# A change to a kernel

A Trainium2 kernel in Tile for eight cores. Each change is traced through the code before it is run; then its result is given, and at the end why.

## The inputs

From the reference program:

~~~python
kernel_name = 'mk_adj_preln_d1_adj_512_03c6d8'
_drawn_inputs = setup_float32
def setup_float32(seed: int = 0):
    np.random.seed(seed)
    _w = jnp.asarray
    def _rec_inputs():
        import jax
        import jax.numpy as jnp
        _gk = jax.random.key(0)
        x = 7.34e-05 + 1 * jax.random.normal(jax.random.fold_in(_gk, 1), (16, 1024, 512), jnp.float32)
        _w = (1.0 + jnp.arange(1024, dtype=jnp.float32)) ** -0.5
        _w = _w / _w.mean()
        _pij = jnp.clip(0.015625 * _w[:, None] * _w[None, :], 0.0, 1.0)
        _a = jax.random.uniform(jax.random.fold_in(_gk, 2), (1024, 1024)) < _pij
        _a = jnp.logical_or(_a, jnp.swapaxes(_a, -1, -2))
        _a = jnp.logical_or(_a, jnp.eye(1024, dtype=bool))
        _af = _a.astype(jnp.float32)
        adj = _af
        return x, adj
    x, adj = _rec_inputs()
    def _L0_gnn_setup():
        import jax, jax.numpy as jnp
        import numpy as np
        B, N, D, H = (16, 1025, 512, 8)
        LN_EPS = 1e-05
        def _make_mask(key, n):
            n_proto = n - 1
            adj = jax.random.bernoulli(key, 0.03, (n_proto, n_proto)).astype(jnp.float32)
            adj = jnp.clip(adj + adj.T + jnp.eye(n_proto, dtype=jnp.float32), 0.0, 1.0)
            mask = jnp.zeros((n, n), dtype=jnp.float32)
            mask = mask.at[0, :].set(1.0).at[:, 0].set(1.0)
            mask = mask.at[1:, 1:].set(adj)
            return mask
        key = jax.random.key(0)
        ks = jax.random.split(key, 7)
        s = 1.0 / np.sqrt(D)
        return {'x': jax.random.normal(ks[0], (B, N, D), dtype=jnp.float32), 'w_qkv': jax.random.uniform(ks[1], (D, 3 * D), dtype=jnp.float32, minval=-s, maxval=s), 'w_proj': jax.random.uniform(ks[2], (D, D), dtype=jnp.float32, minval=-s, maxval=s), 'b_proj': jnp.zeros((D,), dtype=jnp.float32), 'ln_gamma': jnp.ones((D,), dtype=jnp.float32), 'ln_beta': jnp.zeros((D,), dtype=jnp.float32), 'attn_mask': _make_mask(ks[3], N)}
    _L0_gnn_all = _L0_gnn_setup()
    _L0_gnn_in = {k: v for k, v in _L0_gnn_all.items() if k in ('w_qkv', 'w_proj', 'b_proj', 'ln_gamma', 'ln_beta', )}
    del _L0_gnn_all
    return {
        "x": x,
        "adj": adj,
        "L0_gnn_w_qkv": _L0_gnn_in["w_qkv"],
        "L0_gnn_w_proj": _L0_gnn_in["w_proj"],
        "L0_gnn_b_proj": _L0_gnn_in["b_proj"],
        "L0_gnn_ln_gamma": _L0_gnn_in["ln_gamma"],
        "L0_gnn_ln_beta": _L0_gnn_in["ln_beta"],
    }
def setup_float32(seed=0):
    import zlib
    import numpy as np
    out = dict(_drawn_inputs(seed))
    spreads = {'L0_gnn_b_proj': (0.0, 0.1), 'L0_gnn_ln_gamma': (1.0, 0.2), 'L0_gnn_ln_beta': (0.0, 0.1)}
    factors = {}
    for name, (base, spread) in spreads.items():
        noise = np.random.default_rng([zlib.crc32(name.encode()), seed]).standard_normal(out[name].shape)
        drawn = base * np.exp(spread * noise) if base else spread * noise
        out[name] = jnp.asarray(drawn.astype(out[name].dtype))
    for name, factor in factors.items():
        out[name] = (out[name] * factor).astype(out[name].dtype)
    return out
def setup_inputs():
    return {k: jnp.asarray(v).astype(jnp.bfloat16) for k, v in setup_float32(0).items()}
~~~

## The kernel

This version passes the check below. Parts that the changes do not touch are left out, as marked.

~~~python
from contextlib import ExitStack
import concourse.bass as bass
import concourse.tile as tile
from concourse import mybir
from concourse.kernels.custom_comms.mesh import tile_mesh_allgather_device
from concourse.libnrt import ArmIdentity
from concourse.replica_groups import get_dma_mask_from_physical
BF = mybir.dt.bfloat16
F32 = mybir.dt.float32
I32 = mybir.dt.int32
U8 = mybir.dt.uint8
ALU = mybir.AluOpType
ACTF = mybir.ActivationFunctionType
ET = mybir.EngineType
P = 128
N = 1024
D = 512
H = 8
NB = 2
EPS = 1e-5
PREFIX = "L0_gnn_"
CHUNKS = [(0, 0, 512), (0, 512, 512), (1, 0, 256), (1, 256, 256), (1, 512, 128), (1, 640, 128), (1, 768, 128), (1, 896, 128)]
LAT = 150
QLEAD = -8
VLEAD = -1
GS = 1
EARLY = 0
WARM = 11
LNT = 0
PK0 = 2
PKL = 2
PST = 4
PST2 = 2
POOL_MT = (0, 1, 2, 3)
ORDER = (0, 4, 1, 5, 2, 6, 3, 7)
BUFS = dict(T=3, r=2, P=22, E=6, z=3, o=4, z2=3, osb4=2, osb2=2, osb1=4, ot=3)
def input_shard_spec():
    cores = ("core_a", "core_b", "hbm")
    return {"x": (cores, None, None), "adj": (None, cores)}
class Buf:
    def __init__(self, tag, make):
        self.tag, self.make, self.users, self.t = tag, make, [], None
class Task:
    def __init__(self, key, opts, emit, deps=(), allocs=(), uses=(), score=False):
        self.key, self.opts, self.emit, self.score = key, opts, emit, score
        self.allocs = list(allocs)
        self.deps = [d for d in deps if d is not None]
        for b in uses:
            b.users.append(self)
        self.end = self.start = self.eng = None
        self.lag = 0
def plan(tasks, bufs, pre):
# ... lines 53 to 55 left out
    order, ready, outs, left = [], [], {}, {}
# ... lines 57 to 68 left out
    t = 0
    def slot(tag, ahead=0):
        r = ring.setdefault(tag, [])
        i = len(r) + ahead - bufs.get(tag, 1)
# ... lines 73 to 82 left out
    def ready_at(k):
        m = k.base
        for b in k.allocs:
            a = slot(b.tag)
            if a is None:
                return None
            m = max(m, a + LAT)
        return m
    while ready:
        progress = True
        while progress:
# ... lines 94 to 102 left out
            for k in cands:
# ... lines 104 to 107 left out
                if e == "PE":
                    if k.score and not scoring:
# ... lines 110 to 115 left out
                        others = any(c is not k and not c.score and c.opts[0][0] == "PE" for c in cands)
                        if nxt is None and (others or free["ACT"] > t + 300):
                            continue
                    if not k.score and scoring and any(c.score for c in cands):
# ... lines 120 to 131 left out
                order.append(k)
                ready.remove(k)
                for c in outs.get(id(k), ()):
                    own = len(c.opts) == 1 and e == c.opts[0][0]
                    c.base = max(c.base, k.end + k.lag + (0 if k.score and c.score else 60 if own else LAT))
                    left[id(c)] -= 1
                    if not left[id(c)]:
                        ready.append(c)
                progress = True
        nxt = [f for f in free.values() if f > t]
        for k in ready:
            a = ready_at(k)
            if a is not None and a > t:
                nxt.append(a)
        if not nxt:
            if len(order) < len(tasks):
                raise RuntimeError("plan stuck")
            break
        t = min(nxt)
    return order
def careful(tc, ins, out):
# ... lines 153 to 156 left out
    with ExitStack() as es:
        const = es.enter_context(tc.sbuf_pool(name="f_const", bufs=1))
        work = es.enter_context(tc.sbuf_pool(name="f_work", bufs=2))
        dram = es.enter_context(tc.tile_pool(name="f_dram", bufs=1, space=bass.MemoryType.DRAM))
        ps_s = es.enter_context(tc.psum_pool(name="f_ps_s", bufs=2))
        ps_r = es.enter_context(tc.psum_pool(name="f_ps_r", bufs=1))
        mine = dram.tile([NB * N, D], BF, name="f_mine", addr_space="Local")
        every = dram.tile([8, NB * N, D], BF, name="f_every", addr_space="Local")
        adj_mine = dram.tile([N, P], BF, name="f_adj_mine", addr_space="Local")
        adj_all = dram.tile([8, N, P], BF, name="f_adj_all", addr_space="Local")
        nc.sync.dma_start(out=adj_mine[:], in_=adj[:, :])
        tile_mesh_allgather_device(tc, adj_all[:], adj_mine[:], replica_groups=[list(range(8))])
        ident = const.tile([P, P], BF, name="f_ident")
        nc.gpsimd.memset(ident[:], 1.0)
        nc.gpsimd.affine_select(out=ident[:], in_=ident[:], compare_op=ALU.is_equal, fill=0.0, base=0,
                                pattern=[[-1, P]], channel_multiplier=1)
        mhalf = const.tile([P, 1], F32, name="f_mhalf")
        nc.gpsimd.memset(mhalf[:], -0.5)
        wqkv = const.tile([P, 4, 3 * D], BF, name="f_wqkv")
        nc.sync.dma_start(out=wqkv[:], in_=w_qkv[:, :].rearrange("(k p) e -> p k e", p=P))
        wp = const.tile([P, 4, D], BF, name="f_wp")
        nc.sync.dma_start(out=wp[:], in_=w_proj[:, :].rearrange("(k p) e -> p k e", p=P))
        bb, gb, be = (const.tile([P, D], BF, name=f"f_vec{i}") for i in range(3))
        for t, v in zip((bb, gb, be), vin):
            nc.sync.dma_start(out=t[:], in_=v[None, :].to_broadcast([P, D]))
        def normalise(dst, src):
            st = work.tile([P, 6], F32, name="f_st", tag="f_st")
            mv = work.tile([P, 2], F32, name="f_mv", tag="f_mv")
            rs = work.tile([P, 1], F32, name="f_rs", tag="f_rs")
            nc.vector.bn_stats(out=st[:], in_=src)
            nc.vector.bn_aggr(out=mv[:], in_=st[:])
            nc.gpsimd.tensor_scalar(out=rs[:], in0=mv[:, 1:2], scalar1=EPS, scalar2=None, op0=ALU.add)
            nc.gpsimd.tensor_tensor(out=rs[:], in0=rs[:], in1=mhalf[:], op=ALU.pow)
            nc.vector.tensor_scalar(out=dst, in0=src, scalar1=mv[:, 0:1], scalar2=rs[:], op0=ALU.subtract, op1=ALU.mult)
        def flip(dst, src, n):
            for k in range(0, n, 4):
                pt = ps_r.tile([P, 4, P], BF, name="f_pt", tag="f_pt")
                for j in range(4):
                    nc.tensor.transpose(pt[:, j, :], src[:, (k + j) * P:(k + j + 1) * P], ident[:])
                nc.scalar.copy(out=dst[:, k:k + 4, :], in_=pt[:])
        for b in range(NB):
            hT = const.tile([P, 4, N], BF, name="f_hT", tag="f_hT")
            qT = const.tile([64, H, N], BF, name="f_qT", tag="f_qT")
            kT = const.tile([64, H, N], BF, name="f_kT", tag="f_kT")
            vt = const.tile([P, 8, D], BF, name="f_vt", tag="f_vt")
            for t in range(8):
                xt = work.tile([P, D], BF, name="f_x", tag="f_x")
                nc.sync.dma_start(out=xt[:], in_=x[b, t * P:(t + 1) * P, :])
                z = work.tile([P, D], BF, name="f_z", tag="f_z")
# ... lines 206 to 208 left out
            for h in range(H):
                for i, dst in ((0, qT), (1, kT)):
                    for half in range(2):
                        ps = ps_r.tile([P, 512], F32, name="f_psq", tag="f_ps")
                        c = i * D + h * 64
                        for k in range(4):
                            nc.tensor.matmul(ps[0:64, :], lhsT=wqkv[:, k, c:c + 64], rhs=hT[:, k, half * 512:half * 512 + 512],
                                             start=(k == 0), stop=(k == 3))
                        nc.vector.tensor_copy(out=dst[:, h, half * 512:half * 512 + 512], in_=ps[0:64, :])
            for t in range(8):
                ps = ps_r.tile([P, 512], F32, name="f_psv", tag="f_ps")
# ... lines 220 to 223 left out
            for t in range(8):
                ar = work.tile([P, N], BF, name="f_adj", tag="f_adj")
                nc.sync.dma_start(out=ar[:].rearrange("p (r c) -> p r c", r=8), in_=adj_all[:, t * P:(t + 1) * P, :].rearrange("r p c -> p r c"))
                drop = work.tile([P, N], F32, name="f_drop", tag="f_drop")
                nc.vector.tensor_scalar(out=drop[:], in0=ar[:], scalar1=0.0, scalar2=-3e38, op0=ALU.is_equal, op1=ALU.mult)
                osb = work.tile([P, D], BF, name="f_osb", tag="f_osb")
                for h in range(H):
                    S = ps_s.tile([P, N], F32, name="f_S", tag="f_S")
# ... lines 232 to 234 left out
                    sm = work.tile([P, N], F32, name="f_sm", tag="f_sm")
                    nc.vector.tensor_tensor(out=sm[:], in0=S[:], in1=drop[:], op=ALU.add)
                    mx = work.tile([P, 1], F32, name="f_mx", tag="f_mx")
                    nc.vector.tensor_reduce(out=mx[:], in_=sm[:], axis=mybir.AxisListType.X, op=ALU.max)
                    nc.vector.tensor_scalar(out=mx[:], in0=mx[:], scalar1=-0.125, scalar2=None, op0=ALU.mult)
                    pr = work.tile([P, N], BF, name="f_pr", tag="f_pr")
                    tot = work.tile([P, 1], F32, name="f_tot", tag="f_tot")
                    nc.scalar.activation(out=pr[:], in_=sm[:], func=ACTF.Exp, scale=0.125, bias=mx[:], accum_out=tot[:])
                    nc.vector.reciprocal(out=tot[:], in_=tot[:])
                    prT = work.tile([P, 8, P], BF, name="f_prT", tag="f_prT")
                    flip(prT, pr, 8)
                    po = ps_r.tile([P, 512], F32, name="f_po", tag="f_ps")
# ... lines 247 to 251 left out
                ot = work.tile([P, 4, P], BF, name="f_ot", tag="f_ot")
                flip(ot, osb, 4)
                ps = ps_r.tile([P, 512], F32, name="f_psp", tag="f_ps")
                for k in range(4):
                    nc.tensor.matmul(ps[:], lhsT=ot[:, k, :], rhs=wp[:, k, :], start=(k == 0), stop=(k == 3))
                o = work.tile([P, D], BF, name="f_o", tag="f_o")
                nc.vector.tensor_tensor(out=o[:], in0=ps[:], in1=bb[:], op=ALU.add)
                z = work.tile([P, D], BF, name="f_z2", tag="f_z")
                normalise(z[:], o[:])
                xt = work.tile([P, D], BF, name="f_x2", tag="f_x")
# ... lines 262 to 266 left out
                nc.sync.dma_start(out=mine[b * N + t * P:b * N + (t + 1) * P, :], in_=z[:])
        tile_mesh_allgather_device(tc, every[:], mine[:], replica_groups=[list(range(8))])
        for r in range(8):
            for b in range(NB):
                nc.sync.dma_start(out=out[2 * r + b, :, :], in_=every[r, b * N:(b + 1) * N, :])
def kernel(tc, ins, outs):
# ... lines 273 to 276 left out
    out = outs[0]
    place = {}
    for k in range(512):
        a = ArmIdentity(k, n=512)
        place[(k // 128, a.logical)] = a.pa
    def route(k, arm, rank):
        base = arm.logical - arm.logical % 8
        src, dst = place[(k // 128, base + rank)], place[(k // 128, base)]
        return dst, get_dma_mask_from_physical(src.phys, dst.phys)
    outer = ExitStack()
    keep = outer.enter_context(tc.sbuf_pool(name="keep", bufs=1))
    with ExitStack() as es:
        const = es.enter_context(tc.sbuf_pool(name="const", bufs=1))
        work = es.enter_context(tc.sbuf_pool(name="work", bufs=2))
        small = es.enter_context(tc.sbuf_pool(name="small", bufs=6))
        dram = es.enter_context(tc.tile_pool(name="dram", bufs=1, space=bass.MemoryType.DRAM))
        ps_s = es.enter_context(tc.psum_pool(name="ps_s", bufs=BUFS["T"]))
        ps_r = es.enter_context(tc.psum_pool(name="ps_r", bufs=BUFS["r"]))
        pieces = [(ci, j, min(nn, 256)) for ci, (_, _, nn) in enumerate(CHUNKS) for j in range(0, nn, 256)]
        land = [dram.tile([8, rows, D], BF, name=f"land{i}", addr_space="Local") for i, (_, _, rows) in enumerate(pieces)]
        flags = keep.tile([P, 8, 1], F32, name="flags")
        verdict = keep.tile([P, 1], I32, name="verdict")
        maskT = [const.tile([P, 8, 512], I32, name=f"maskT{g}") for g in range(2)]
        maskb = const.tile([P, 8, 512], U8, name="maskb")
        cc = es.enter_context(
            tc.collective(replica_groups=[list(range(8))], shared_outs=[z[:] for z in land] + [flags[:]] + [maskb[:], maskT[1][:]],
                          sems=len(pieces) + 3)
        )
        es.enter_context(tc.manual_schedule(engines={ET.PE, ET.Activation, ET.DVE, ET.Pool, ET.SP}))
        engs = {"PE": nc.tensor, "ACT": nc.scalar, "DVE": nc.vector, "POOL": nc.gpsimd, "SP": nc.sync}
        tasks = []
        def task(*a, **k):
            t = Task(*a, **k)
            tasks.append(t)
            return t
        def wbuf(tag, shape, dt=BF):
            return Buf(tag, lambda: work.tile(shape, dt, name=tag, tag=tag, bufs=BUFS[tag]))
        def rbuf(shape, dt=F32):
            return Buf("r", lambda: ps_r.tile(shape, dt, name="r", tag="r"))
        def cbuf(tag, shape):
            return Buf(tag, lambda: const.tile(shape, BF, name=tag, tag=tag))
        def arrival(ns):
            k = Task(0, [], None)
            k.end = ns
            return k
        ident = const.tile([P, P], BF, name="ident")
        nc.gpsimd.memset(ident[:], 1.0)
        nc.gpsimd.affine_select(
            out=ident[:], in_=ident[:], compare_op=ALU.is_equal, fill=0.0, base=0,
            pattern=[[-1, P]], channel_multiplier=1,
        )
        pid = nc.gpsimd.partition_id()
        kinds = const.tile([P, 8, 2], F32, name="kinds")
        keepv = const.tile([P, 2], F32, name="keepv")
        for r in range(8):
            nc.gpsimd.memset(kinds[:, r, 0:1], 1.0 if r in POOL_MT else -1.0)
            nc.gpsimd.memset(kinds[:, r, 1:2], -1.0 if r in POOL_MT else 1.0)
        nc.gpsimd.tensor_copy(out=keepv[:], in_=kinds[:, bass.ds(pid, 1), :].rearrange("p a b -> p (a b)"))
        idle = work.tile([P, 512], BF, name="idle", tag="z2", bufs=BUFS["z2"])
        nc.vector.memset(idle[:], 0.0)
        warm = ps_s.tile([P, 512], F32, name="T", tag="T")
        for _ in range(WARM):
            nc.tensor.matmul(warm[:], lhsT=idle[:, 0:P], rhs=idle[:], start=True, stop=True)
        mhalf = const.tile([P, 4], F32, name="mhalf")
        nc.gpsimd.memset(mhalf[:], -0.5)
        xs, xin = [[], []], [[], []]
        def load_x(b, q, eng, ns):
            t = const.tile([P, 2, D], BF, name=f"x{b}_{q}")
            eng.dma_start(out=t[:], in_=x[b, 256 * q:256 * q + 256, :].rearrange("(t p) d -> p t d", p=P))
            xs[b] += [t[:, 0, :], t[:, 1, :]]
            a = arrival(ns)
            xin[b] += [a, a]
        wq, win = {}, {}
        def load_w(i, h, eng, ns):
            t = const.tile([P, 4, 256], BF, name=f"w{i}{h}")
            eng.dma_start(out=t[:], in_=w_qkv[:, i * D + h * 256:i * D + h * 256 + 256].rearrange("(k p) e -> p k e", p=P))
            for c in range(2):
                wq[(i, 2 * h + c)] = t[:, :, c * P:(c + 1) * P]
                win[(i, 2 * h + c)] = arrival(ns)
        wp = const.tile([P, 4, D], BF, name="wp")
# ... lines 357 to 377 left out
        for nm, v in (("bb", b_proj), ("gb", gamma), ("be", beta)):
            t = const.tile([P, D], BF, name=nm)
# ... lines 380 to 387 left out
        wpin = arrival(20000)
        units, stream = [], []
        turns = [(ci, p) for ci in range(len(CHUNKS)) for p in range(4)]
        for ci, p in turns:
            b, n0, nn = CHUNKS[ci]
            g = 512 // nn
            last = ci == len(CHUNKS) - 1
            mts = (0, 1, 4, 5, 2, 3, 6, 7) if last else {1: ORDER, 2: (0, 1, 4, 5, 2, 3, 6, 7), 4: tuple(range(8))}[g]
            u = dict(ci=ci, b=b, n0=n0, nn=nn, p=p, P={}, first=len(stream))
            stream += [(u, list(mts[i:i + g])) for i in range(0, 8, g)]
            u["last"] = len(stream) - 1
            units.append(u)
        def need(b, p, half):
            return min(u["first"] for u in units if u["b"] == b and u["p"] == p and (u["n0"] >= 512) == (half == 1))
        hT = [Buf("hT0", lambda: const.tile([P, 4, N], BF, name="hT0", tag="hT0")), cbuf("hT1", [P, 4, N])]
        vt = [const.tile([P, 8, H, 65], BF, name=f"v{b}") for b in range(NB)]
        for b in range(NB):
            nc.gpsimd.memset(vt[b][:, :, :, 64:65], 1.0)
        def rstd(dst, var, n):
            ve = small.tile([P, n], F32, name="ve", tag=f"ve{n}")
            nc.gpsimd.tensor_scalar(out=ve[:], in0=var, scalar1=EPS, scalar2=None, op0=ALU.add)
            nc.gpsimd.tensor_tensor(out=dst, in0=ve[:], in1=mhalf[:, 0:n], op=ALU.pow)
        def copy(e, dst, src):
            if e == "ACT":
                nc.scalar.copy(out=dst, in_=src)
            else:
                nc.vector.tensor_copy(out=dst, in_=src)
        hin = {}
        lnst = {}
        ACT_STATS = ((0, 2),)
        EV = -1000
        def ln(b, t, key):
            q = (b, t // 2)
            if q in ACT_STATS:
                if t % 2 == 0:
                    return
                def sums(e):
                    lnst[q] = [const.tile([P, 2], F32, name=f"{nm}{b}_{t}") for nm in ("sm", "nm", "sq", "rs")]
                    for i in range(2):
                        nc.scalar.activation(out=wp[:, 0, :], in_=xs[b][t - 1 + i], func=ACTF.Copy, accum_out=lnst[q][0][:, i:i + 1])
                def mean(e):
                    nc.gpsimd.tensor_scalar(out=lnst[q][1][:], in0=lnst[q][0][:], scalar1=-1.0 / D, scalar2=None, op0=ALU.mult)
                def squares(e):
                    for i in range(2):
                        nc.scalar.activation(out=wp[:, 0, :], in_=xs[b][t - 1 + i], func=ACTF.Square,
                                             bias=lnst[q][1][:, i:i + 1], accum_out=lnst[q][2][:, i:i + 1])
                    while late_loads:
                        late_loads.pop(0)()
                def rs_(e):
                    ve = small.tile([P, 2], F32, name="ve", tag="ve2")
                    nc.gpsimd.tensor_scalar(out=ve[:], in0=lnst[q][2][:], scalar1=1.0 / D, scalar2=EPS, op0=ALU.mult, op1=ALU.add)
                    nc.gpsimd.tensor_tensor(out=lnst[q][3][:], in0=ve[:], in1=mhalf[:, 0:2], op=ALU.pow)
                s1 = task(key - 50, [("ACT", 1280)], sums, deps=[xin[b][t]])
                s2 = task(key - 50, [("POOL", 200)], mean, deps=[s1])
                s3 = task(key - 50, [("ACT", 1480)], squares, deps=[s2])
                r = task(key - 50, [("POOL", 950)], rs_, deps=[s3])
            else:
                def stats(e):
                    lnst[q] = (small.tile([P, 2, 6], F32, name="st", tag="st"),
                               small.tile([P, 2, 2], F32, name="mv", tag="mv"),
                               small.tile([P, 2], F32, name="rs", tag="rs"))
                    st, mv, rs = lnst[q]
                    for i in range(2):
                        nc.vector.bn_stats(out=st[:, i, :], in_=xs[b][t - 1 + i])
                    for i in range(2):
                        nc.vector.bn_aggr(out=mv[:, i, :], in_=st[:, i, :])
                if t % 2 == 0:
                    return
                s = task(key, [("DVE", 1400)], stats, deps=[xin[b][t]])
                def rs_(e):
                    rstd(lnst[q][2][:], lnst[q][1][:, :, 1], 2)
                r = task(key - 50, [("POOL", 950)], rs_, deps=[s])
            for tt in (t - 1, t):
                zb, pb = wbuf("z", [P, D]), rbuf([P, 4, P], BF)
                if b == 0 and tt >= LNT:
                    pb = Buf("T", lambda: ps_s.tile([P, 4, P], BF, name="T", tag="T"))
                def app(e, tt=tt, zb=zb):
                    if q in ACT_STATS:
                        nc.vector.tensor_scalar(
                            out=zb.t[:], in0=xs[b][tt], scalar1=lnst[q][1][:, tt % 2:tt % 2 + 1],
                            scalar2=lnst[q][3][:, tt % 2:tt % 2 + 1], op0=ALU.add, op1=ALU.mult)
                        return
                    st, mv, rs = lnst[q]
                    nc.vector.tensor_scalar(
                        out=zb.t[:], in0=xs[b][tt], scalar1=mv[:, tt % 2, 0:1], scalar2=rs[:, tt % 2:tt % 2 + 1],
                        op0=ALU.subtract, op1=ALU.mult)
                def tr(e, zb=zb, pb=pb):
                    for k in range(4):
                        nc.tensor.transpose(pb.t[:, k, :], zb.t[:, k * P:(k + 1) * P], ident[:])
                def ev(e, tt=tt, pb=pb):
                    dst = hT[b].t[:, :, tt * P:(tt + 1) * P]
                    if e == "ACT":
                        nc.scalar.activation(out=dst, in_=pb.t[:], func=ACTF.Relu)
                    else:
                        nc.vector.tensor_scalar(out=dst, in0=pb.t[:], scalar1=0.0, scalar2=None, op0=ALU.max)
                z = task(key - 20, [("DVE", 330)], app, deps=[r], allocs=[zb])
                x_ = task(key, [("PE", 430 if b == 0 else 270)], tr, deps=[z], allocs=[pb], uses=[zb])
                hin[(b, tt)] = task(EV + key, [("ACT", 480), ("DVE", 350)], ev, deps=[x_, hin.get((b, 0))],
                                    allocs=[hT[b]] if tt == 0 else [], uses=[pb])
                def xb(e, tt=tt):
                    engs[e].tensor_tensor(out=xs[b][tt], in0=xs[b][tt], in1=be[:], op=ALU.add)
                hin[("x", b, tt)] = task(need(b, 3, 0) + tt, [("POOL", 1110), ("DVE", 340)], xb, deps=[z, vin])
        d1 = need(1, 0, 0)
        for t in range(8):
# ... lines 492 to 494 left out
        def nz(e):
            nc.vector.tensor_scalar(out=adjl.t[:], in0=adjl.t[:], scalar1=0.0, scalar2=None, op0=ALU.is_equal)
        binary = task(-190, [("DVE", 330)], nz, deps=[adjin], uses=[adjl])
        mrd = []
        pb = rbuf([P, 8, P], BF)
        def mtr(e, pb=pb):
            for j in range(8):
                nc.tensor.transpose(pb.t[:, j, :], adjl.t[:, j, :], ident[:])
        turned = task(-400, [("PE", 540)], mtr, deps=[binary], allocs=[pb], uses=[adjl])
        for g in range(2):
            mb = wbuf("P", [P, 512], I32 if g else U8)
            got = maskT[1] if g else maskb
            def mev(e, g=g, mb=mb, pb=pb):
                src = pb.t[:, :, 64 * g:64 * g + 64]
                dst = mb.t[:].rearrange("p (a j) -> p j a", j=8)
                if g:
                    nc.scalar.activation(out=dst, in_=src, func=ACTF.Identity, scale=keepv[:, 1:2], bias=keepv[:, 0:1])
                else:
                    nc.scalar.activation(out=dst, in_=src, func=ACTF.Copy, scale=-1.0, bias=1.0)
            def mbc(e, g=g, mb=mb, got=got):
                sem = cc.sems[len(pieces) + 1 + g]
                cc.remote_dma_broadcast_einops(got[:], mb.t[:], remote_sem=sem,
                                               repeat="R p f -> S p R f")
                cc.wait_inc(sem, 16, acquire=[got[:]])
            a = task(-240 + g, [("ACT", 660 if g else 480)], mev, deps=[turned], allocs=[mb], uses=[pb])
            a = task(-300 + g, [("POOL", 1000)], mbc, deps=[a, vin if g else None], uses=[mb])
            a.lag = 13000 if g else 5000
            mrd.append(a)
        mrd = {1: [mrd[1]] * 8, 0: [mrd[0]] * 8}
        for mt in range(8):
            def wid(e, mt=mt):
                one = 1.0 if mt in POOL_MT else -1.0
                if e == "ACT":
                    nc.scalar.activation(out=maskT[0][:, mt, :], in_=maskb[:, mt, :], func=ACTF.Copy, scale=one)
                else:
                    engs[e].tensor_scalar(out=maskT[0][:, mt, :], in0=maskb[:, mt, :], scalar1=one, scalar2=None, op0=ALU.mult)
            mrd[0][mt] = task(ORDER.index(mt) - 2, [("DVE", 600), ("ACT", 480)], wid, deps=[mrd[0][mt]])
        qk, qkb = {}, {}
        for b in range(NB):
            for p in range(4):
                for which, half in ((1, 0), (0, 0), (1, 1), (0, 1)):
# ... lines 536 to 538 left out
                    def mm(e, b=b, p=p, which=which, half=half, pb=pb):
                        for k in range(4):
                            nc.tensor.matmul(pb.t[:], lhsT=wq[(which, p)][:, k, :],
                                             rhs=hT[b].t[:, k, half * 512:half * 512 + 512], start=(k == 0), stop=(k == 3))
                    def ev(e, pb=pb, ob=ob):
                        copy(e, ob.t[:], pb.t[:])
                    if (b, half) == (0, 0) and p < EARLY:
                        pb.tag, pb.make = "T", lambda: ps_s.tile([P, 512], F32, name="T", tag="T")
                        a = None
                        for c in range(2):
                            def part(e, c=c, p=p, which=which, pb=pb):
                                for k in range(4):
                                    nc.tensor.matmul(pb.t[:, c * 256:c * 256 + 256], lhsT=wq[(which, p)][:, k, :],
                                                     rhs=hT[0].t[:, k, c * 256:c * 256 + 256], start=(k == 0), stop=(k == 3))
                            a = task(key - 50, [("PE", 640)], part, deps=[win[(which, p)], a] + [hin[(0, 2 * c + i)] for i in range(2)],
                                     allocs=[] if c else [pb], uses=[hT[0]])
                    else:
                        a = task(key, [("PE", 1060)], mm, deps=[win[(which, p)]] + [hin[(b, 4 * half + i)] for i in range(4)],
                                 allocs=[pb], uses=[hT[b]])
                    qk[(b, p, which, half)] = task(EV + key, [("DVE", 620), ("ACT", 480)], ev, deps=[a], allocs=[ob], uses=[pb])
                    qkb[(b, p, which, half)] = ob
        vrd = {}
        for b in range(NB):
            for p in range(4):
                for g in range(2):
                    pb = rbuf([P, 4, P])
                    key = need(b, p, 0) + VLEAD + 2 * g
                    def mm(e, b=b, p=p, g=g, pb=pb):
                        for i in range(4):
                            for k in range(4):
                                nc.tensor.matmul(pb.t[:, i, :], lhsT=hT[b].t[:, k, (4 * g + i) * P:(4 * g + i + 1) * P],
                                                 rhs=wq[(2, p)][:, k, :], start=(k == 0), stop=(k == 3))
                    def ev(e, b=b, p=p, g=g, pb=pb):
                        copy(e, vt[b][:, 4 * g:4 * g + 4, 2 * p:2 * p + 2, 0:64],
                             pb.t[:].rearrange("p m (h d) -> p m h d", h=2))
                    a = task(key, [("PE", 1060)], mm, deps=[win[(2, p)]] + [hin[(b, 4 * g + i)] for i in range(4)],
                             allocs=[pb], uses=[hT[b]])
                    vrd[(b, p, g)] = task(EV + key, [("DVE", 620), ("ACT", 480)], ev, deps=[a], uses=[pb])
        prev = None
        for s, (u, mts) in enumerate(stream):
            b, n0, nn, p, ci = u["b"], u["n0"], u["nn"], u["p"], u["ci"]
            g, qh = len(mts), n0 // 512
            T = Buf("T", lambda: ps_s.tile([P, 2, 512], F32, name="T", tag="T"))
            E, Pt = wbuf("E", [P, 512, 2]), wbuf("P", [P, 512, 2])
            khs = sorted({mt // 4 for mt in mts})
            def sc(e, b=b, p=p, n0=n0, nn=nn, qh=qh, mts=mts, T=T):
                qb = qkb[(b, p, 0, qh)].t
                for i, mt in enumerate(mts):
                    kb = qkb[(b, p, 1, mt // 4)].t
                    mo = (mt % 4) * P
                    for a in range(2):
                        r = slice(64 * a, 64 * a + 64)
                        nc.tensor.matmul(T.t[:, a, i * nn:(i + 1) * nn], lhsT=kb[r, mo:mo + P],
                                         rhs=qb[r, n0 % 512:n0 % 512 + nn], start=True, stop=True)
            def ex(e, T=T, E=E):
                nc.scalar.activation(out=E.t[:].rearrange("p n a -> p a n"), in_=T.t[:], func=ACTF.Exp, scale=0.125)
            prev = task(s, [("PE", 270)], sc, deps=[prev, qk[(b, p, 0, qh)]] + [qk[(b, p, 1, h)] for h in khs],
                        allocs=[T], uses=[qkb[(b, p, 0, qh)]] + [qkb[(b, p, 1, h)] for h in khs], score=True)
            x_ = task(s, [("ACT", 905)], ex, deps=[prev], allocs=[E], uses=[T])
            runs = []
            for i, mt in enumerate(mts):
                if runs and (mt in POOL_MT) == runs[-1][2]:
                    runs[-1][1] = i + 1
                else:
                    runs.append([i, i + 1, mt in POOL_MT])
            for ri, (i0, i1, pl) in enumerate(runs):
                def mk(e, E=E, Pt=Pt, i0=i0, i1=i1, pl=pl, mts=mts, n0=n0, nn=nn):
                    w = slice(i0 * nn, i1 * nn)
                    o_, i_ = (z.t[:].rearrange("p n a -> p (n a)").bitcast(I32)[:, w] for z in (Pt, E))
                    m = maskT[n0 // 512][:, mts[i0]:mts[i0] + i1 - i0, n0 % 512:n0 % 512 + nn]
                    if i1 - i0 == 1:
                        m = m[:, 0, :]
                    else:
                        o_, i_ = (z.rearrange("p (g n) -> p g n", n=nn) for z in (o_, i_))
                    engs[e].tensor_tensor(out=o_, in0=i_, in1=m, op=ALU.mult if pl else ALU.bitwise_and)
                n = (i1 - i0) * nn
                mtask = task(s - (40 if ci == len(CHUNKS) - 1 else 0), [("POOL", 100 + 2 * n)] if pl else [("DVE", 70 + 1.05 * n)], mk,
                             deps=[x_, u["P"][mts[0]][2] if ri else None] + [mrd[qh][mt] for mt in mts[i0:i1]], allocs=[Pt] if ri == 0 else [], uses=[E])
                for i in range(i0, i1):
                    u["P"][mts[i]] = (Pt, i * nn, mtask)
        recips = const.tile([P, NB, 8, H], F32, name="recips")
        ones = const.tile([P, P], BF, name="ones")
        nc.gpsimd.memset(ones[:], 1.0)
        allnorms = []
        for ci, (b, n0, nn) in enumerate(CHUNKS):
            nt = nn // P
            us = [u for u in units if u["ci"] == ci]
            osb = wbuf(f"osb{nt}", [P, nt, D])
            ysb = osb
            norms = []
            for u in us:
                for hs in ((0, 1),) if nt < 4 else ((0,), (1,)):
                    pb = rbuf([P, 512])
                    nh, h0 = len(hs), 2 * u["p"] + hs[0]
                    key = u["last"] + 2
                    def av(e, u=u, hs=hs, pb=pb, b=b, nt=nt):
                        for t in range(nt):
                            for j, a in enumerate(hs):
                                c = 65 * (t * len(hs) + j)
                                for i, mt in enumerate(ORDER):
                                    Pt, off, _ = u["P"][mt]
                                    nc.tensor.matmul(pb.t[:, c:c + 65],
                                                     lhsT=Pt.t[:, off + t * P:off + (t + 1) * P, a],
                                                     rhs=vt[b][:, mt, 2 * u["p"] + a, :], start=(i == 0), stop=(i == 7))
                    def nm(e, h0=h0, nh=nh, pb=pb, nt=nt, osb=osb, b=b, n0=n0):
                        o4 = pb.t[:, 0:65 * nt * nh].rearrange("p (t h e) -> p t h e", t=nt, h=nh)
                        r = recips[:, b, n0 // P:n0 // P + nt, h0:h0 + nh]
                        nc.vector.reciprocal(out=r, in_=o4[:, :, :, 64])
                        dst = osb.t[:, 0:nt, h0 * 64:(h0 + nh) * 64].rearrange("p t (h e) -> p t h e", h=nh)
                        nc.vector.tensor_tensor(out=dst, in0=o4[:, :, :, 0:64],
                                                in1=r[:, :, :, None].to_broadcast([P, nt, nh, 64]), op=ALU.mult)
                    x_ = task(key, [("PE", 270 * nt * nh)], av,
                              deps=[u["P"][m][2] for m in range(8)] + [vrd[(b, u["p"], g)] for g in range(2)],
                              allocs=[pb], uses=list({id(u["P"][m][0]): u["P"][m][0] for m in range(8)}.values()))
                    norms.append(task(EV + key, [("DVE", 280 + 70 * nt * nh)], nm, deps=[x_] + norms[:1],
                                      allocs=[osb] if not norms else [], uses=[pb]))
            allnorms += norms
            ys = []
            for t in range(nt):
                pb, ot, pc, ob, z2 = rbuf([P, 4, P], BF), wbuf("ot", [P, 4, P]), rbuf([P, 512]), wbuf("o", [P, D]), wbuf("z2", [P, D])
                key = us[-1]["last"] + (2 + PST * t if nn == 512 else (PK0 if ci < 4 else PKL) + PST2 * t)
                sm = {}
                def pa(e, t=t, pb=pb, osb=osb):
                    for k in range(4):
                        nc.tensor.transpose(pb.t[:, k, :], osb.t[:, t, k * P:(k + 1) * P], ident[:])
                def pae(e, pb=pb, ot=ot):
                    copy(e, ot.t[:], pb.t[:])
                def pp(e, ot=ot, pc=pc):
                    for k in range(4):
                        nc.tensor.matmul(pc.t[:], lhsT=ot.t[:, k, :], rhs=wp[:, k, :], start=(k == 0), stop=(k == 3))
                def po(e, pc=pc, ob=ob):
                    nc.vector.tensor_tensor(out=ob.t[:], in0=pc.t[:], in1=bb[:], op=ALU.add)
                def st(e, ob=ob, sm=sm):
                    sm["st"] = small.tile([P, 6], F32, name="st2", tag="st2")
                    sm["mv"] = small.tile([P, 2], F32, name="mv2", tag="mv2")
                    sm["rs"] = small.tile([P, 1], F32, name="rs2", tag="rs2")
                    nc.vector.bn_stats(out=sm["st"][:], in_=ob.t[:])
                    nc.vector.bn_aggr(out=sm["mv"][:], in_=sm["st"][:])
                def rs(e, sm=sm):
                    rstd(sm["rs"][:], sm["mv"][:, 1:2], 1)
                    sm["nm"] = small.tile([P, 1], F32, name="nm2", tag="nm2")
                    nc.gpsimd.tensor_scalar(out=sm["nm"][:], in0=sm["mv"][:, 0:1], scalar1=sm["rs"][:], scalar2=-1.0,
                                            op0=ALU.mult, op1=ALU.mult)
                def zz(e, ob=ob, z2=z2, sm=sm):
                    if e == "ACT":
                        nc.scalar.activation(out=z2.t[:], in_=ob.t[:], func=ACTF.Identity, scale=sm["rs"][:], bias=sm["nm"][:])
                    else:
                        nc.vector.tensor_scalar(out=z2.t[:], in0=ob.t[:], scalar1=sm["rs"][:], scalar2=sm["nm"][:],
                                                op0=ALU.mult, op1=ALU.add)
                def zg(e, z2=z2):
                    nc.vector.tensor_tensor(out=z2.t[:], in0=z2.t[:], in1=gb[:], op=ALU.mult)
                def ox(e, ob=ob, b=b, i=n0 // P + t):
                    engs[e].tensor_tensor(out=ob.t[:], in0=ob.t[:], in1=xs[b][i], op=ALU.add)
                def yy(e, t=t, ob=ob, z2=z2, ysb=ysb):
                    engs[e].tensor_tensor(out=ysb.t[:, t, :], in0=z2.t[:], in1=ob.t[:], op=ALU.add)
                if ci == len(CHUNKS) - 1:
                    X = Buf("T", lambda: ps_s.tile([P, 4, P], BF, name="T", tag="T"))
                    Y = Buf("T", lambda: ps_s.tile([P, 512], F32, name="T", tag="T"))
                    w = None
                    for k0, k1 in ((0, 3), (3, 4)):
                        def pa2(e, k0=k0, k1=k1):
                            for k in range(k0, k1):
                                nc.tensor.transpose(X.t[:, k, :], osb.t[:, 0, k * P:(k + 1) * P], ident[:])
                        def pae2(e, k0=k0, k1=k1):
                            copy(e, ot.t[:, k0:k1, :], X.t[:, k0:k1, :])
                        def pp2(e, k0=k0, k1=k1):
                            if k0 == 0:
                                nc.tensor.matmul(Y.t[:], lhsT=ident[:], rhs=bb[:], start=True, stop=False)
                            for k in range(k0, k1):
                                nc.tensor.matmul(Y.t[:], lhsT=ot.t[:, k, :], rhs=wp[:, k, :], start=False, stop=(k == 3))
                        b1 = task(key, [("PE", 70 * (k1 - k0))], pa2, deps=norms[k0:k1] + [prev, w],
                                  allocs=[] if k0 else [X], uses=[osb])
                        b2 = task(EV + key, [("DVE", 80 + 70 * (k1 - k0)), ("ACT", 170 + 80 * (k1 - k0))][::-1 if k0 == 0 else 1], pae2, deps=[b1],
                                  allocs=[] if k0 else [ot], uses=[X])
                        w = task(key, [("PE", 270 * (k1 - k0) + (0 if k0 else 270))], pp2, deps=[b2, wpin, vin, w],
                                 allocs=[] if k0 else [Y], uses=[ot])
                    def st2(e):
                        sm["st"] = small.tile([P, 6], F32, name="st2", tag="st2")
                        sm["mv"] = small.tile([P, 2], F32, name="mv2", tag="mv2")
                        sm["rs"] = small.tile([P, 1], F32, name="rs2", tag="rs2")
                        nc.vector.bn_stats(out=sm["st"][:], in_=Y.t[:])
                        nc.vector.bn_aggr(out=sm["mv"][:], in_=sm["st"][:])
                    def zz2(e):
                        nc.vector.tensor_scalar(out=z2.t[:], in0=Y.t[:], scalar1=sm["mv"][:, 0:1], scalar2=sm["rs"][:],
                                                op0=ALU.subtract, op1=ALU.mult)
                    def ox2(e, b=b, i=n0 // P):
                        nc.vector.tensor_tensor(out=ob.t[:], in0=Y.t[:], in1=xs[b][i], op=ALU.add)
                    def rs2(e):
                        rstd(sm["rs"][:], sm["mv"][:, 1:2], 1)
                    b3 = task(key, [("DVE", 820)], st2, deps=[w], uses=[Y])
                    b4 = task(key - 500, [("POOL", 800)], rs2, deps=[b3])
                    b5 = task(key, [("DVE", 600)], ox2, deps=[b3, hin[("x", b, n0 // P)]], allocs=[ob], uses=[Y])
                    b6 = task(key, [("DVE", 600)], zz2, deps=[b4, b5], allocs=[z2], uses=[Y])
                    b7 = task(key, [("DVE", 340)], zg, deps=[b6], uses=[z2])
                    ys.append(task(key, [("DVE", 340)], yy, deps=[b7], uses=[ob, z2]))
                    continue
                a1 = task(key, [("PE", 270)], pa, deps=norms, allocs=[pb], uses=[osb])
                a2 = task(EV + key, [("DVE", 350), ("ACT", 480)], pae, deps=[a1], allocs=[ot], uses=[pb])
                a3 = task(key, [("PE", 1060)], pp, deps=[a2, wpin], allocs=[pc], uses=[ot])
                a4 = task(EV + key, [("DVE", 620)], po, deps=[a3, vin], allocs=[ob], uses=[pc])
                a5 = task(key, [("DVE", 820)], st, deps=[a4], uses=[ob])
                a6 = task(key - 500, [("POOL", 1050)], rs, deps=[a5])
                a7 = task(key, [("DVE", 330), ("ACT", 480)], zz, deps=[a6], allocs=[z2], uses=[ob])
                a8 = task(key, [("DVE", 340)], zg, deps=[a7], uses=[z2])
                a9 = task(key, [("DVE", 340), ("POOL", 1110)][:1 if ci > 2 else 2], ox, deps=[a7, hin[("x", b, n0 // P + t)]], uses=[ob])
                ys.append(task(key, [("DVE", 340), ("POOL", 1110)][:1 if ci > 2 else 2], yy, deps=[a8, a9], uses=[ob, z2]))
            for pi, (pc_, j0, rows) in enumerate(pieces):
                if pc_ != ci:
                    continue
                r0, t0, tn = n0 + j0, j0 // P, rows // P
                def ship(e, pi=pi, b=b, r0=r0, rows=rows, t0=t0, tn=tn, ysb=ysb):
                    y = ysb.t[:, t0:t0 + tn, :]
                    ld = land[pi]
                    slot = cc.sems[pi]
                    own = out[b, r0:r0 + rows, :].rearrange("(t p) d -> p t d", p=P)
                    others = out.rearrange("(r b) n d -> b r n d", b=2)[b, 1:8, r0:r0 + rows, :].rearrange("r (a n) d -> a r (n d)", a=16)
                    src = ld[1:8].rearrange("r (a n) d -> a r (n d)", a=16)
                    for k, arm in enumerate(tc.SwitchCoreId([ET.Pool, ET.SP], n=512)):
                        rank = arm.logical % 8
                        if rank:
                            pa, m = route(k, arm, rank)
                            cc.remote_dma(
                                ld[rank].rearrange("(t p) d -> p t d", p=P), y,
                                remote_sem=slot, pid=pa.pnc, routing_id=pa.rid, dma_engine_mask=m)
                        else:
                            cc.wait_entry_barrier(synchronizes=[ld[:]])
                            inc = sum(route(k, arm, r)[1].bit_count() for r in range(1, 8))
                            cc.wait_inc(slot, inc, acquire=[ld[:]])
                            nc.sync.dma_start(out=own, in_=y)
                            nc.sync.dma_start(out=others, in_=src)
                sh = task(us[-1]["last"] + (6 if t0 + tn == nt else 2), [("POOL", 900)], ship, deps=ys[t0:t0 + tn] + ([sh] if pi else []))
                ysb.users.append(sh)
        okt = const.tile([P, 1], BF, name="okt")
        okf = const.tile([P, 1], F32, name="okf")
        fb_ = rbuf([P, 1])
        def ck1(e):
            flat = recips[:].rearrange("p b t h -> p (b t h)")
            lo = const.tile([P, NB * 8 * H], BF, name="lo")
            nc.vector.tensor_scalar(out=lo[:], in0=flat, scalar1=1e-20, scalar2=None, op0=ALU.is_ge)
            nc.vector.scalar_tensor_tensor(out=lo[:], in0=flat, scalar=1e20, in1=lo[:], op0=ALU.is_le, op1=ALU.mult)
            nc.vector.tensor_reduce(out=okt[:], in_=lo[:], axis=mybir.AxisListType.X, op=ALU.min)
        def ck2(e):
            nc.tensor.matmul(fb_.t[:], lhsT=ones[:], rhs=okt[:], start=True, stop=True)
        def ck3(e):
            nc.vector.tensor_scalar(out=okf[:], in0=fb_.t[:], scalar1=float(P), scalar2=None, op0=ALU.is_ge)
        def ck4(e):
            cc.remote_dma_broadcast_einops(flags[:], okf[:], remote_sem=cc.sems[len(pieces)],
                                           repeat="R p f -> S p R f")
            cc.wait_inc(cc.sems[len(pieces)], 16, acquire=[flags[:]])
        def ck5(e):
            nc.vector.tensor_reduce(out=verdict[:], in_=flags[:].rearrange("p r f -> p (r f)"),
                                    axis=mybir.AxisListType.X, op=ALU.min)
        LATE = len(stream)
        c1 = task(LATE + 3, [("DVE", 900)], ck1, deps=allnorms + ys)
        c2 = task(LATE + 3, [("PE", 200)], ck2, deps=[c1], allocs=[fb_])
        c3 = task(EV, [("DVE", 150)], ck3, deps=[c2], uses=[fb_])
        c4 = task(LATE, [("POOL", 1000)], ck4, deps=[c3, sh])
        task(10 * LATE, [("DVE", 150)], ck5, deps=[c4] + ys)
        order = plan(tasks, BUFS, pre)
        for k in order:
# ... lines 799 to 806 left out
~~~

## The check

Each version is built for the chip and then run in the instruction-level simulator with its race detector on. The run must end, and the outputs must be finite and agree with the reference within bounds. A version can fail by a data race, a semaphore race, a deadlock, NaN or inf, wrong values, a read of memory that it has not written, or a refusal by the build. The simulator fills memory that was never written with NaN and refuses most reads of bytes that still belong to an earlier tile. Tile gives a tile its slot at its first write; tiles of one tag take their slots in the order in which the code first writes them, while other ready work may be reordered; a deadlock over slots is found when the kernel is built. The race detector takes semaphore waits and drains, with what follows from them, as order. Queue order serves between TensorE's matmuls and transposes, except in the row-tile case below; on another engine it does not order a compute instruction's write after an earlier compute instruction's read, whatever the distance. It also counts as data races, when nothing orders them, two engines on one PSUM bank and 32-partition quadrant, reads included; two matmuls from different row tiles of one tiling mode into one bank and quadrant; and two Pool instructions in which different Q7 cores both read or both write the same 16 partitions, the cores being counted from each operand's start partition. A wait on an engine's compute instruction covers its earlier compute instructions. Most reads of SBUF or PSUM bytes last written under another tensor's name are refused, padding included.

## Change 1, to the kernel above

~~~diff
--- before.py
+++ after.py
@@ -298,9 +298,10 @@
         verdict = keep.tile([P, 1], I32, name="verdict")
         maskT = [const.tile([P, 8, 512], I32, name=f"maskT{g}") for g in range(2)]
         maskb = const.tile([P, 8, 512], U8, name="maskb")
+        clear = const.tile([P, 8, 1], F32, name="clear")
         cc = es.enter_context(
-            tc.collective(replica_groups=[list(range(8))], shared_outs=[z[:] for z in land] + [flags[:]] + [maskb[:], maskT[1][:]],
-                          sems=len(pieces) + 3)
+            tc.collective(replica_groups=[list(range(8))], shared_outs=[z[:] for z in land] + [flags[:]] + [maskb[:], maskT[1][:], maskT[0][:], clear[:]],
+                          sems=len(pieces) + 4)
         )
         es.enter_context(tc.manual_schedule(engines={ET.PE, ET.Activation, ET.DVE, ET.Pool, ET.SP}))
         engs = {"PE": nc.tensor, "ACT": nc.scalar, "DVE": nc.vector, "POOL": nc.gpsimd, "SP": nc.sync}
@@ -616,6 +617,20 @@
                              deps=[x_, u["P"][mts[0]][2] if ri else None] + [mrd[qh][mt] for mt in mts[i0:i1]], allocs=[Pt] if ri == 0 else [], uses=[E])
                 for i in range(i0, i1):
                     u["P"][mts[i]] = (Pt, i * nn, mtask)
+        done = const.tile([P, 1], F32, name="done")
+        seen = const.tile([P, 1], F32, name="seen")
+        def hs1(e):
+            nc.vector.memset(done[:], 1.0)
+        def hs2(e):
+            sem = cc.sems[len(pieces) + 3]
+            cc.remote_dma_broadcast_einops(clear[:], done[:], remote_sem=sem, repeat="R p f -> S p R f")
+            cc.wait_inc(sem, 16, acquire=[clear[:]])
+        def hs3(e):
+            nc.gpsimd.tensor_copy(out=seen[:], in_=clear[:, 0, :])
+        cleared = task(0, [("DVE", 100)], hs1, deps=list({id(m): m for u in units if u["n0"] < 512 for _, _, m in u["P"].values()}.values()))
+        cleared = task(0, [("POOL", 1000)], hs2, deps=[cleared])
+        cleared.lag = 5000
+        cleared = task(0, [("POOL", 150)], hs3, deps=[cleared])
         recips = const.tile([P, NB, 8, H], F32, name="recips")
         ones = const.tile([P, P], BF, name="ones")
         nc.gpsimd.memset(ones[:], 1.0)
@@ -746,27 +761,33 @@
                 if pc_ != ci:
                     continue
                 r0, t0, tn = n0 + j0, j0 // P, rows // P
-                def ship(e, pi=pi, b=b, r0=r0, rows=rows, t0=t0, tn=tn, ysb=ysb):
+                spot = pi - len(pieces) + 2
+                def ship(e, spot=spot, pi=pi, b=b, r0=r0, rows=rows, t0=t0, tn=tn, ysb=ysb):
                     y = ysb.t[:, t0:t0 + tn, :]
-                    ld = land[pi]
                     slot = cc.sems[pi]
                     own = out[b, r0:r0 + rows, :].rearrange("(t p) d -> p t d", p=P)
-                    others = out.rearrange("(r b) n d -> b r n d", b=2)[b, 1:8, r0:r0 + rows, :].rearrange("r (a n) d -> a r (n d)", a=16)
-                    src = ld[1:8].rearrange("r (a n) d -> a r (n d)", a=16)
+                    if spot >= 0:
+                        ld = maskT[0][:]
+                        cells = ld.bitcast(BF)[:, :, 512 * spot:512 * spot + 512]
+                        others = out.rearrange("(r b) n d -> b n r d", b=2)[b, r0:r0 + P, 1:8, :]
+                        src, y2 = cells[:, 1:8, :], ysb.t[:, 0, :]
+                    else:
+                        ld, y2 = land[pi][:], y
+                        others = out.rearrange("(r b) n d -> b r n d", b=2)[b, 1:8, r0:r0 + rows, :].rearrange("r (a n) d -> a r (n d)", a=16)
+                        src = land[pi][1:8].rearrange("r (a n) d -> a r (n d)", a=16)
                     for k, arm in enumerate(tc.SwitchCoreId([ET.Pool, ET.SP], n=512)):
                         rank = arm.logical % 8
                         if rank:
                             pa, m = route(k, arm, rank)
-                            cc.remote_dma(
-                                ld[rank].rearrange("(t p) d -> p t d", p=P), y,
-                                remote_sem=slot, pid=pa.pnc, routing_id=pa.rid, dma_engine_mask=m)
+                            dst = cells[:, rank, :] if spot >= 0 else land[pi][rank].rearrange("(t p) d -> p t d", p=P)
+                            cc.remote_dma(dst, y2, remote_sem=slot, pid=pa.pnc, routing_id=pa.rid, dma_engine_mask=m)
                         else:
-                            cc.wait_entry_barrier(synchronizes=[ld[:]])
+                            cc.wait_entry_barrier(synchronizes=[ld])
                             inc = sum(route(k, arm, r)[1].bit_count() for r in range(1, 8))
-                            cc.wait_inc(slot, inc, acquire=[ld[:]])
+                            cc.wait_inc(slot, inc, acquire=[ld])
                             nc.sync.dma_start(out=own, in_=y)
                             nc.sync.dma_start(out=others, in_=src)
-                sh = task(us[-1]["last"] + (6 if t0 + tn == nt else 2), [("POOL", 900)], ship, deps=ys[t0:t0 + tn] + ([sh] if pi else []))
+                sh = task(us[-1]["last"] + (6 if t0 + tn == nt else 2), [("POOL", 900)], ship, deps=ys[t0:t0 + tn] + ([sh] if pi else []) + ([cleared] if spot >= 0 else []))
                 ysb.users.append(sh)
         okt = const.tile([P, 1], BF, name="okt")
         okf = const.tile([P, 1], F32, name="okf")
~~~

### Trace

1. Hunks in order.
- Hunk 1: new const tile `clear` [P,8,1] F32; `shared_outs` gains `maskT[0][:]` and `clear[:]`; the semaphore count goes from `len(pieces)+3` to `+4`.
- Hunk 2: `done` and `seen` [P,1] F32; tasks hs1 (DVE memset), hs2 (Pool broadcast and wait on `cc.sems[len(pieces)+3]`), hs3 (Pool copy of `clear[:, 0, :]`).
- Hunk 3: `ship` takes `spot`; for `spot >= 0` the remote destination becomes a BF view of `maskT[0]` instead of `land[pi]`, the `others` store reads SBUF, and `cleared` joins the deps.

2. Which pieces move? CHUNKS gives widths 512, 512, 256, 256, 128, 128, 128, 128. Cut at 256 these make 2+2+1+1+1+1+1+1 = 10 pieces. `spot = pi - 10 + 2`, so pi=0 gives -8, pi=5 gives -3, pi=8 gives 0 and pi=9 gives 1. Pieces 8 and 9 are chunks 6 and 7 (n0 = 768 and 896), with rows=128, nt=1, t0=0, tn=1. Hence `ysb.t[:, 0, :]` is the whole [128,512] piece, and `r0:r0 + P` covers exactly its rows.

3. Shapes. `maskT[0]` is [128,8,512] I32, 16 KiB per partition; as BF it is [128,8,1024]. Spot 0 takes columns 0:512 and spot 1 takes 512:1024, which are disjoint. `cells[:, rank, :]` is [128,512], matching `y2`. The store source `cells[:, 1:8, :]` is [128,7,512]. `out.rearrange("(r b) n d -> b n r d", b=2)[b, r0:r0 + P, 1:8, :]` is also [128,7,512], and entry r goes to out[2r+b], the same batch that the old `others` line addressed. Partitions are in dim 0 on the SBUF side. Values land correctly.

4. Semaphores. Ten pieces use 0..9, flags 10, the mask broadcasts 11 and 12, and hs2 uses 13; 14 are reserved. `clear` and `done` have the shape and dtype of `flags` and `okf`, and the threshold 16 fits the same broadcast form. Slots 8 and 9 still receive one remote DMA per rank 1..7, with `inc` summed over the same masks. No index is shared, so no other increment can meet the new wait.

5. Can the eight Pool queues block each other? Every core emits the same order. In hs2 each core sends before it waits. Rank 0's wait in an earlier `ship` needs only sends that the others issue before reaching that same point. `cleared` depends on masks of chunks 0, 2 and 3, none of which depends on pieces 8 or 9. No cycle appears. The left-out plan lines cannot create a dependency here; the printed ones have none from those masks to the last ships.

6. First writers. `done` is memset before the broadcast. `clear` is filled by the broadcast and acquired before hs3 reads it. `seen` is only written. The parts of `maskT[0]` read by the final store are exactly cells 1..7, all written by remote ranks under the same name. Nothing unwritten is read. Added space is 32+4+4 bytes plus padding in const, which is small.

7. The central question: are all rank 0 reads of `maskT[0]` finished before another core writes over them? The readers are `engs[e].tensor_tensor(out=o_, in0=i_, in1=m, ...)` with n0 < 512, on Pool for mt 0..3 and on DVE for mt 4..7. The signal is `nc.vector.memset(done[:], 1.0)`, then the Pool broadcast, then the wait, hs3 and `remote_dma` on the sending core.

8. DVE readers. The plan puts hs1 after every listed mask task. The broadcast reads `done`, so it must wait on the DVE memset; a wait on an engine's compute instruction covers its earlier compute instructions. The DVE reads are therefore ordered before the signal.

9. Earlier writers of `maskT[0]`: `wid` on DVE or ACT. Each mk waits for its `wid` through the tile itself, so DVE and Pool have both passed those writes before hs2. Closed by mk's read of `maskT[n0 // 512]`.

10. Pool readers. In the printed code `deps` feeds `plan`, which computes an order. hs1 writes only `done` and touches no byte that a Pool mask task touches, so Tile's tracking gives the memset no wait on Pool. The line `deps=list({id(m): m ...})` orders the emission, not completion. The emission loop is partly left out; no printed line turns a dep into a semaphore.

11. Could the Pool reads be covered by the broadcast being on Pool's own queue? The Trainium skill's GPSIMD page states that consecutive Pool instructions are not a barrier between the Q7 cores: one core may start instruction N+1 while others still work on N. Its DMA page has a pair of Q7 cores generate the descriptors. So the broadcast can be issued while another core still reads its partitions of `maskT[0]`. Queue order off TensorE does not order a compute instruction's write after an earlier compute instruction's read.

12. Could another chain cover them? Chunk 3 with p=3 runs mts [0,1], [4,5], [2,3], [6,7]; call the last stream index L. The last Pool read is at L-1 and the last DVE read at L. E has 6 slots, so `ex` at L+1 waits for the mask task at L-5, not L-1. PE's `av` for this unit does wait on Pool through Pt, but a DVE `nm` after it comes later: `av` is 270·2·2 = 1080 ns, while hs1 has key 0 and is ready 150 ns after the last mask. A Pool `rs` whose internal read-after-write needs a wait would cover L-1 if it fell between; chunk 3's own `rs` comes later still, and chunk 2's are due some steps after its last unit, probably before L-1. No certain chain is found.

13. Sender side. On ranks 1..7 hs3 reads `clear` on Pool after the acquired wait, and `ship` for spots 0 and 1 depends on `cleared`. The sender is held properly behind the signal. The gap lies in what rank 0's signal promises, not in how it is received.

14. Pieces 8 and 9 against each other. At piece 9 rank 0 names all of `maskT[0]` in the barrier and acquire, which makes it wait locally for piece 8's SBUF store. Remote writes of piece 9 may arrive during that store but touch the other 512 columns. Only over-waiting results.

15. Weighing. Indices, shapes, semaphores and queue progress close. The open fault is rank 0's Pool mask reads of `maskT[0]` against the remote writes into it: the signal waits for a DVE memset that carries no wait on Pool, and Pool's queue order is not completion. The long delay before chunk 6 would keep the values right, but a detector that accepts only semaphores and drains should still report the pair. The doubt is whether issuing the broadcast on Pool brings an internal completion wait on Pool, which the printed lines do not show. The forecast is a data race.

Verdict before the run: it fails with a data race (chance of passing: 43 in 100).

### Result

The version failed with a data race.

~~~text
concourse.bass_interp.WorkerRaceCondition: Worker process crashed during simulation: 1 (exit code 1)
Worker 1 raised bass_rust.RaceCondition: Multi-core race on maskT0_126: prior op issued by core 0, current op issued by core 2 (detected on core 0)
WRITE(maskT0_126) without proper synchronization with prior op READ(maskT0_126) which is core 0 Pool instruction #140, but this WRITE is only synchronized with core 0 Pool instructions through #139.
Prior Instruction I-5632 :  PL TensorTensor out=[dt.int32@P_5631_set:[[512, 128], [1, 512]]] in=[dt.int32@E_5563_set:[[512, 128], [1, 512]], dt.int32@maskT0_126_set+1280:[[4096, 128], [512, 2], [1, 256]]] op=AluOpType.mult  update:S[Pool_88]++1 layer=timed_kernel
Current Instruction I-10128 :  PL RemoteDMAHostgenTriggerAnt wait:S[monotonic_255]>=R[Pool_monotonic_255_cnt] out=[dt.bfloat16@maskT0_126_set+2560:[[8192, 128], [1, 512]]] in=[dt.bfloat16@osb1_8569_set:[[512, 128], [1, 512]]] local_sem_update=SyncUpdate(sync_type='semaphore', id=128, ant_name='DMAHOSTGEN1_88', update_mode='sem-add-imm', update_value=16, update_reg=None) dma_engine_masks=[65535] alu_ops=[0] n_srcs=[1] n_dsts=[1] dst_core_ids=[4] dst_routing_ids=[0] dst_write_sems=[110] dst_write_sem_names=['collective_9_88'] src_core_ids=[256] src_read_sems=[256] src_read_sem_names=['']  layer= [cut]
Prior Instruction Traceback:
File "kernel.py", line 822, in kernel
k.emit(k.eng)
File "kernel.py", line 614, in mk
engs[e].tensor_tensor(out=o_, in0=i_, in1=m, op=ALU.mult if pl else ALU.bitwise_and)
Current Instruction Traceback:
File "kernel.py", line 822, in kernel
k.emit(k.eng)
File "kernel.py", line 783, in ship
cc.remote_dma(dst, y2, remote
~~~

## Trying a fix

Steps 10 to 12 found it: Pool #140 reads `maskT0_126_set+1280`, mt 2 and 3 from column 256, chunk 3's last Pool mask. Core 2's write is ordered only through #139. The `done` memset needs a wait on a later Pool instruction.

~~~diff
--- before.py
+++ after.py
@@ -620,6 +620,9 @@
         done = const.tile([P, 1], F32, name="done")
         seen = const.tile([P, 1], F32, name="seen")
+        tick = const.tile([P, 1], F32, name="tick")
+        def hs0(e):
+            nc.gpsimd.memset(tick[:], 1.0)
         def hs1(e):
-            nc.vector.memset(done[:], 1.0)
+            nc.vector.tensor_copy(out=done[:], in_=tick[:])
         def hs2(e):
             sem = cc.sems[len(pieces) + 3]
@@ -628,5 +631,6 @@
         def hs3(e):
             nc.gpsimd.tensor_copy(out=seen[:], in_=clear[:, 0, :])
-        cleared = task(0, [("DVE", 100)], hs1, deps=list({id(m): m for u in units if u["n0"] < 512 for _, _, m in u["P"].values()}.values()))
+        cleared = task(0, [("POOL", 100)], hs0, deps=list({id(m): m for u in units if u["n0"] < 512 for _, _, m in u["P"].values()}.values()))
+        cleared = task(0, [("DVE", 100)], hs1, deps=[cleared])
         cleared = task(0, [("POOL", 1000)], hs2, deps=[cleared])
         cleared.lag = 5000
~~~

`hs0` is emitted after every mask that reads `maskT[0]`, and the DVE copy must wait for its `tick`, which covers Pool through #140. The broadcast waits for the copy, which covers the DVE masks. The cost is one more [P, 1] tile and one Pool instruction; no semaphore index or count changes. What remains is that the plan shifts slightly, or that the store or barrier on `maskT[0]` hides a second race. A pass is more likely. Chance of passing: 83 in 100.

The patched version was refused by the build.

~~~text
ValueError: Not enough space for pool "small" with 1.875 kb per partition, max_allocated=0 in MemoryType.SB. There was 1.84375 kb per partition left
Pool allocated at kernel.py:291
~~~

### A second try, on top of the first

The build stopped before any simulation, so the run says nothing against the first cause; the patch fell short on space. Pool `small` needs 1.875 kb per partition and 1.84375 kb was left, so 0.03125 kb, or 32 bytes, is missing. The line `tick = const.tile([P, 1], F32, name="tick")` added one tile to `const`, and a small SBUF tile is padded to 32 bytes per partition. The version without `tick` was built and simulated, so that tile alone took the missing bytes. The repair has to carry the Pool signal in a tile already there. `seen` serves: `hs3` first writes it after the broadcast, which waits for the DVE copy into `done`, and so for the read of `seen`. Shrinking another buffer would alter more for the same 32 bytes.

~~~diff
--- before.py
+++ after.py
@@ -620,9 +620,8 @@
         done = const.tile([P, 1], F32, name="done")
         seen = const.tile([P, 1], F32, name="seen")
-        tick = const.tile([P, 1], F32, name="tick")
         def hs0(e):
-            nc.gpsimd.memset(tick[:], 1.0)
+            nc.gpsimd.memset(seen[:], 1.0)
         def hs1(e):
-            nc.vector.tensor_copy(out=done[:], in_=tick[:])
+            nc.vector.tensor_copy(out=done[:], in_=seen[:])
         def hs2(e):
             sem = cc.sems[len(pieces) + 3]
~~~

The tiles are again those of the version that was built, so `small` should fit. The Pool memset of `seen` still follows all the masks, and the DVE copy waits for it. When `hs3` rewrites `seen`, the copy's read is over, because the broadcast waited for `done`. The two Pool writes of `seen` fall on the same partitions and cores. A second race around the final stores may still show, since no run has yet gone past the first. Chance of passing: 84 in 100.

The patched version passed the check.

The pass confirms that the build has room again and that Pool's mask reads are ordered before the remote writes; the patched version was not run on a chip. The patch cures the fault. It gives up an overlap: DVE's copy, and what queues behind it, waits for Pool's masks. "chunk 3's last Pool mask" is an inference: `+1280` fits mt 2 and 3 of chunk 3 for each of the four p.

## Why change 1 failed

What decides the case is the rule of the check: a wait on an engine's compute instruction covers its earlier compute instructions, and a dep that only feeds `plan` adds no wait. Before the change `maskT[0]` was not in `shared_outs` and only its own core wrote it, while the landed pieces had their own `land` tiles, so no Pool read of it had to be over before a peer sent.

On a chip only the checker objects as far as the print shows: the overwrite comes with chunk 7, long after #140, though that timing is not run and no semaphore guarantees it.

The trace in hindsight. Steps 10 and 11 decided it. Steps 7 and 13 hold: `cc.wait_inc` itself executes nothing and holds no engine, but hs3 reads `clear`, so the wait runs on Pool at hs3, before the `remote_dma` behind it. Step 5 treats `cc.wait_inc` in hs2 and in `ship` as a Pool wait, which by default it is not: the wait of hs2 falls on hs3, and the wait of `ship` falls on the store on SP that reads the landed rows; its finding of no cycle stands. As to step 14, the columns are disjoint, so nothing turned on the local wait. Step 12's timing was a guess, and its 150 ns is 60 ns in the printed `plan` when the last mask task is the DVE one, because hs1 has DVE as its only option; the result settles that no chain covered #140, and it settles against step 15's doubt that the broadcast might bring its own Pool wait. Step 6 called the added space small, which did not show how little was left: after the change one more padded tile of 32 bytes no longer fitted. Steps 5 and 10 touched left-out lines.

To carry over. When a broadcast gives peers permission to overwrite a buffer, check that it is ordered after the last read on each engine that read the buffer. A wait by the broadcast, or by the write of its source, on that read or on a later compute instruction of the same engine serves; a planner dependency alone adds no semaphore wait.
